# A change to a kernel

A Trainium2 kernel in raw Bass. Each change is traced through the code before it is run; then its result is given, and at the end why.

## The inputs

The reference program's inputs, by name, type and shape:

~~~text
x: float32 [10000, 512]
src: int32 [5000]
dst: int32 [5000]
edge_attr_20: float32 [5000, 20]
edge_attr_3: float32 [5000, 3]
edge_weight: float32 [5000]
L0_gnn_W: float32 [3, 512, 512]
L0_gnn_b: float32 [3, 512]
L0_gnn_gamma: float32 [3, 512]
L0_gnn_beta: float32 [3, 512]
L1_gnn_W_in2f_s: float32 [128, 128]
L1_gnn_W_in2f_v: float32 [128, 128]
L1_gnn_Wf1: float32 [20, 128]
L1_gnn_bf1: float32 [128]
L1_gnn_Wf2: float32 [128, 768]
L1_gnn_bf2: float32 [768]
L1_gnn_W1_s: float32 [256, 128]
L1_gnn_W1_v: float32 [256, 128]
L1_gnn_W2_s: float32 [128, 128]
L1_gnn_W2_v: float32 [128, 128]
~~~

## The kernel

This version passes the check below. Parts that the changes do not touch are left out, as marked.

~~~python
from contextlib import ExitStack
import numpy as np
import concourse.bass as bass
from concourse import mybir
F32, F32R = mybir.dt.float32, mybir.dt.float32r
BF16, I32 = mybir.dt.bfloat16, mybir.dt.int32
ALU, ACT, AX = mybir.AluOpType, mybir.ActivationFunctionType, mybir.AxisListType
P = 128
BN_EPS = LN_EPS = 1e-5
LOG2 = float(np.log(2.0))
Y0 = float(1.0 / np.sqrt(4.0 * np.pi))
Y1_SCALE = float(np.sqrt(3.0 / (4.0 * np.pi)))
# ... lines 13 to 16 left out
    def __init__(self, engine, sem, base=0):
        self.engine, self.sem, self.base, self.n = engine, sem, base, 0
# ... lines 19 to 22 left out
class Machine:
    def __init__(self, nc, ctx, n_nodes, n_edges, d):
        self.nc, self.ctx = nc, ctx
        self.N, self.E, self.D = n_nodes, n_edges, d
# ... lines 27 to 30 left out
        self.ET = -(-n_edges // P)
# ... lines 32 to 43 left out
    def sb(self, name, shape, dt=F32):
        return self.ctx.enter_context(self.nc.sbuf_tensor(name, shape, dt))
    def ps(self, name, shape, dt=F32):
        return self.ctx.enter_context(self.nc.psum_tensor(name, shape, dt))
    def sem(self, name):
        self.counters.append(self.nc.alloc_semaphore(name=name))
        return self.counters[-1]
# ... lines 51 to 60 left out
    def tile(self, b, j):
        n = self.lanes(b)
        return 4 * self.nth(b) + j + (0 if self.kinds[b] == "E" else self.ET), n, j * n
def stage(function):
    def run(m, *args):
        m.counters = []
        function(m, *args)
        m.nc.clear_and_free_semaphores(m.counters)
        m.nc.all_engine_barrier()
    return run
def rows_from(table, row, partitions, tiles, stride, width, word=0, words=1):
    return bass.AP(table.tensor, table.offset + row * width + word,
                   [[width, partitions], [stride * width, tiles], [1, words]])
class Turn:
# ... lines 75 to 78 left out
    def slot(self, off, ring):
        return (self.s + off) % ring
    def round(self, off, ring):
        return self.group * (self.size // ring) + (self.s + off) // ring
# ... lines 83 to 92 left out
def ge(engine, sem, value):
    if not isinstance(value, int) or value > 0:
        engine.wait_ge(sem, value)
@stage
def order_edges(m, k, s, a):
    nc, ET, NC, C = m.nc, m.ET, m.NCOL, m.C
    G4 = ET // 4
    made, filled, packed = m.sem("ord_made"), m.sem("ord_filled"), m.sem("ord_packed")
    key_in = [m.sem(f"ord_key_in{i}") for i in range(2)]
    raw_in, par_in, end_in, plain_in = (m.sem(f"ord_{n}") for n in ("raw_in", "par_in", "end_in", "plain_in"))
    w_in = [m.sem(f"ord_w_in{i}") for i in range(2)]
    hot = [m.sem(f"ord_hot{i}") for i in range(2)]
    turned, turned_out, counted, pre_in, pre_ps = (m.sem(f"ord_{n}") for n in ("turned", "turned_out", "counted", "pre_in", "pre_ps"))
    root, inverses, vec, ranked_nodes = (m.sem(f"ord_{n}") for n in ("root", "inverses", "vec", "ranked_nodes"))
    new_ps, base, look_ps, looked, rank_ps, ranked = ([m.sem(f"ord_{n}{i}") for i in range(2)]
                                                      for n in ("new_ps", "base", "look_ps", "looked", "rank_ps", "ranked"))
    ends, flagged, lanes_hot, tiles_hot, sorted_ps, sorted_out, near_ps = (m.sem(f"ord_{n}") for n in ("ends", "flagged", "lanes_hot", "tiles_hot", "sorted_ps", "sorted_out", "near_ps"))
    srcs, ids, free, free_in, free_ps = (m.sem(f"ord_{n}") for n in ("srcs", "ids", "free", "free_in", "free_ps"))
    cols, colsT, colsT_out, rows_out = (m.sem(f"ord_{n}") for n in ("cols", "colsT", "colsT_out", "rows_out"))
    signs, signed, wt, whi, wlo = (m.sem(f"ord_{n}") for n in ("signs", "signed", "wt", "whi", "wlo"))
    listed = [m.sem(f"ord_listed{i}") for i in range(4)]
    CH = 10
    def weight_step(t, late):
        n, off = divmod(t - 4 - late, 4)
        return n if off == 0 and 0 <= n < 2 * C else None
    with nc.Block() as block:
        @block.sync
        def _(sp):
            sp.wait_ge(filled, 2)
            for i, key in enumerate((a.dst, a.src)):
                sp.dma_start(s.key[i][0:m.EP, :], key.rearrange("(p t) -> p t", t=ET)).then_inc(key_in[i], 16)
            for dst, src in zip(s.raw, (a.weight, a.attr3, a.attr20)):
                src = src if len(src.shape) == 2 else src.rearrange("(e o) -> e o", o=1)
                sp.dma_start(dst[0:m.EP, :], src.rearrange("(p t) w -> p (t w)", t=ET)).then_inc(raw_in, 16)
            with nc.allow_non_contiguous_dma(reason="parameters by partition, once"):
                for i, par in enumerate((a.b, a.gamma, a.beta)):
                    for layer in range(m.L):
                        sp.dma_start(k.param[:, i, layer * C:(layer + 1) * C],
                                     par[layer].rearrange("(c p) -> p c", p=P)).then_inc(par_in, 16)
# ... lines 132 to 135 left out
            for r in range(4):
                ge(sp, listed[r], 16 * (NC // 4))
            sp.dma_start(k.node_at[0:m.PPT, ET:2 * ET, :],
                         a.others[0:m.FREE, :].rearrange("(p t) w -> p t w", t=ET)).then_inc(plain_in, 16)
# ... lines 140 to 145 left out
            lo, hi = k.parts[0]
            sp.dma_start(k.sel[:, lo * P:hi * P], a.match_rows[lo * P:hi * P].rearrange("(o n) -> o n", o=1)
                         .to_broadcast([P, (hi - lo) * P])).then_inc(k.match_in[0], 16)
            sp.dma_start(own[:, lo * m.EPT:hi * m.EPT], a.own_rows[lo * m.EPT:hi * m.EPT].rearrange("(o n) -> o n", o=1)
                         .to_broadcast([P, (hi - lo) * m.EPT])).then_inc(k.own_in[0], 16)
            sp.wait_ge(plain_in, 16)
            sp.wait_ge(end_in, 16)
        @block.gpsimd
        def _(pool):
            nc.gpsimd.iota(k.count[:], [[1, P]], base=0, channel_multiplier=0,
                           allow_small_or_imprecise_dtypes=True).then_inc(made, 1)
            nc.gpsimd.memset(k.ident[:], 0.0).then_inc(packed, 1)
            nc.gpsimd.memset(k.ones[:], 1.0).then_inc(packed, 1)
            nc.gpsimd.iota(k.part[:], [[0, 1]], base=0, channel_multiplier=1,
                           allow_small_or_imprecise_dtypes=True).then_inc(made, 1)
            nc.gpsimd.iota(s.nodeid[:, :, 0], [[P, NC]], base=0, channel_multiplier=1).then_inc(made, 1)
            nc.gpsimd.iota(s.nodef[:], [[P, NC]], base=0, channel_multiplier=1,
                           allow_small_or_imprecise_dtypes=True).then_inc(made, 1)
            nc.gpsimd.memset(s.minus[:], -1).then_inc(made, 1)
            ge(pool, packed, 2)
            nc.gpsimd.affine_select(out=k.ident[:], in_=k.ident[:], compare_op=ALU.not_equal, fill=1.0,
                                    base=0, pattern=[[-1, P]], channel_multiplier=1).then_inc(made, 1)
            nc.gpsimd.affine_select(out=k.before[:], in_=k.ones[:], compare_op=ALU.is_gt, fill=0.0,
                                    base=0, pattern=[[1, P]], channel_multiplier=-1).then_inc(made, 1)
            nc.gpsimd.affine_select(out=k.after[:], in_=k.ones[:], compare_op=ALU.is_gt, fill=0.0,
                                    base=0, pattern=[[-1, P]], channel_multiplier=1).then_inc(made, 1)
            nc.gpsimd.memset(s.shift[:], 0.0).then_inc(packed, 1)
            nc.gpsimd.memset(s.first[:], 0.0).then_inc(packed, 1)
            nc.gpsimd.memset(k.node_at[:], SKIP).then_inc(made, 1)
            ge(pool, packed, 4)
            nc.gpsimd.affine_select(out=s.shift[:], in_=s.shift[:], compare_op=ALU.not_equal, fill=1.0,
                                    base=-1, pattern=[[-1, P]], channel_multiplier=1).then_inc(made, 1)
            nc.gpsimd.affine_select(out=s.first[:], in_=s.first[:], compare_op=ALU.not_equal, fill=1.0,
                                    base=-(P - 2), pattern=[[1, P]], channel_multiplier=P).then_inc(made, 1)
            ge(pool, made, 11)
            nc.gpsimd.affine_select(out=s.stay[:], in_=k.ident[:], compare_op=ALU.not_equal, fill=1.0,
                                    base=-(P - 2) * P - (P - 1), pattern=[[1, P]], channel_multiplier=P).then_inc(made, 1)
            nc.gpsimd.memset(k.payload[:].bitcast(F32), 1.0).then_inc(packed, 1)
            ge(pool, packed, 5)
            ge(pool, raw_in, 48)
            at_word = 2
            for piece, wide in zip(s.raw, (1, 3, 20)):
                nc.gpsimd.tensor_copy(k.payload[0:m.EP, :, at_word:at_word + wide].bitcast(F32),
                                      piece[0:m.EP, :].rearrange("p (t w) -> p t w", w=wide)).then_inc(packed, 1)
                at_word += wide
            ge(pool, key_in[1], 16)
            nc.gpsimd.tensor_copy(k.payload[:, :, 0], s.key[1][:]).then_inc(packed, 1)
            ge(pool, ranked_nodes, 1)
            ge(pool, flagged, 1)
            for c in range(NC):
                ge(pool, listed[c % 4], 16 * (c // 4))
                pool.indirect_dma_start(a.others, bass.IndirectOffsetOnAxis(ap=s.place_node[:, c:c + 1], axis=0),
                                        s.nodeid[:, c, :], None,
                                        bounds_check=m.N - 1, oob_is_err=False).then_inc(listed[c % 4], 16)
# ... lines 200 to 205 stand in the diff
            def heads(i):
                dve.wait_ge(key_in[i], 16)
                nc.vector.tensor_scalar(s.tmp[i][:], s.key[i][:], 7, None, ALU.logical_shift_right)
                v.link(nc.vector.tensor_scalar(s.tmp2[i][:], s.key[i][:], P - 1, None, ALU.bitwise_and))
                nc.vector.tensor_copy(s.colf[i][:], s.tmp[i][:])
                v.link(nc.vector.tensor_copy(s.lof[i][:], s.tmp2[i][:]))
                nc.vector.tensor_tensor(s.hot_col[i][:], k.count[:, 0:NC].unsqueeze(1).to_broadcast([P, ET, NC]),
                                        s.colf[i][:].unsqueeze(2).to_broadcast([P, ET, NC]), ALU.is_equal).then_inc(hot[i], 1)
                nc.vector.tensor_tensor(s.hot_lo[i][:], k.count[:].unsqueeze(1).to_broadcast([P, ET, P]),
                                        s.lof[i][:].unsqueeze(2).to_broadcast([P, ET, P]), ALU.is_equal).then_inc(hot[i], 1)
            def starts(i):
                nc.vector.tensor_tensor_scan(s.scan[i][:], k.ones[:, 0:NC], s.cnt[i][:], 0.0, ALU.mult, ALU.add)
                dve.wait_ge(pre_ps, i + 1)
                v.link(nc.vector.tensor_copy(s.pre[i][:], s.ps_look[i][:, 0:2]))
                nc.vector.scalar_tensor_tensor(s.base[i][0][:, 0:NC], s.scan[i][:], s.pre[i][:, 0:1], s.cnt[i][:],
                                               ALU.add, ALU.subtract).then_inc(base[i], 1)
            def advance(i, t):
                dve.wait_ge(new_ps[i], t + 1)
                dve.wait_ge(base[i], t + 1)
                ge(dve, look_ps[i], t)
                nc.vector.tensor_tensor(s.base[i][(t + 1) % 2][:, 0:NC], s.base[i][t % 2][:, 0:NC], s.ps_new[i][:, 0:NC],
                                        ALU.add).then_inc(base[i], 1)
            def looks(i, t):
                dve.wait_ge(look_ps[i], t + 1)
                ge(dve, looked[i], t - 1)
                nc.vector.scalar_tensor_tensor(s.junk[i][t % 2][:], s.ps_look[i][:, NC:2 * NC], 1.0, s.hot_col[i][:, t, :],
                                               ALU.mult, ALU.mult, accum_out=s.dinv[i][:, t:t + 1])
                if i == 0:
                    nc.vector.scalar_tensor_tensor(s.junk4[t % 2][:], s.ps_look[i][:, 2 * NC:3 * NC], 1.0, s.hot_col[i][:, t, :],
                                                   ALU.mult, ALU.mult, accum_out=s.tail[:, t:t + 1])
                nc.vector.scalar_tensor_tensor(s.junk2[i][t % 2][:], s.ps_look[i][:, 0:NC], 1.0, s.hot_col[i][:, t, :],
                                               ALU.mult, ALU.mult, accum_out=s.pos[i][:, t:t + 1]).then_inc(looked[i], 1)
# ... lines 238 to 246 left out
            nc.vector.tensor_scalar(s.unt[:], s.nodef[:], float(m.N), None, ALU.is_ge)
# ... lines 248 to 253 left out
            v.link(nc.vector.tensor_copy(s.cnt[0][:], s.ps_cnt[:, 0:NC]))
            nc.vector.tensor_reduce(s.rowsum[0][:, 0:1], s.cnt[0][:], axis=AX.X, op=ALU.add)
            v.link(nc.vector.tensor_tensor(s.unt[:], s.unt[:], s.cnt[0][:], ALU.add))
            v.link(nc.vector.tensor_scalar(s.unt[:], s.unt[:], 0.0, None, ALU.is_equal))
            nc.vector.tensor_reduce(s.rowsum[0][:, 1:2], s.unt[:], axis=AX.X, op=ALU.add).then_inc(pre_in, 1)
            v.link(nc.vector.tensor_tensor_scan(s.scan_u[:], k.ones[:, 0:NC], s.unt[:], 0.0, ALU.mult, ALU.add))
# ... lines 260 to 264 left out
            v.link(nc.vector.tensor_copy(s.cnt[1][:], s.ps_rank[0][:, 0:NC]))
# ... lines 266 to 268 left out
            v.link(nc.vector.scalar_tensor_tensor(s.flag[:], s.base[0][0][:, 0:NC], -1.0, s.flag[:], ALU.add, ALU.add))
            for table in s.base[0]:
                nc.vector.tensor_copy(table[:, 2 * NC:3 * NC], s.flag[:]).then_inc(ends, 1)
            nc.vector.memset(s.rowsum[1][:, 1:2], 0.0)
            nc.vector.tensor_reduce(s.rowsum[1][:, 0:1], s.cnt[1][:], axis=AX.X, op=ALU.add).then_inc(pre_in, 1)
            dve.wait_ge(root, 1)
            v.link(nc.vector.reciprocal(s.base[0][0][:, NC:2 * NC], s.std[:]))
            for other in (s.base[0][1], s.base[1][0], s.base[1][1]):
                nc.vector.tensor_copy(other[:, NC:2 * NC], s.base[0][0][:, NC:2 * NC]).then_inc(inverses, 1)
# ... lines 278 to 293 left out
            for i in range(2):
                dve.wait_ge(looked[i], ET)
# ... lines 296 to 336 left out
            v.link(nc.vector.scalar_tensor_tensor(s.last[:], keyf, float(m.N), s.last[:], ALU.is_lt, ALU.mult))
            v.link(nc.vector.tensor_scalar(s.last[:], s.last[:], s.lanes[:, 0:1], None, ALU.mult))
            v.link(nc.vector.tensor_scalar(s.freef[:], s.last[:], -1.0, s.lanes[:, 0:1], ALU.mult, ALU.add))
            nc.vector.tensor_reduce(s.frees[:, 0:1], s.freef[:], axis=AX.X, op=ALU.add).then_inc(free_in, 1)
# ... lines 341 to 351 left out
            nc.vector.tensor_copy(k.node_at[:, 0:ET, 0], s.nodes[:]).then_inc(ids, 1)
# ... lines 353 to 357 left out
            nc.vector.tensor_copy(k.node_at[:, 0:ET, 1], s.leaves[:]).then_inc(ids, 1)
            v.link(nc.vector.scalar_tensor_tensor(s.srt_src[:], s.leaves[:], -MARK, s.srt_src[:], ALU.mult, ALU.add))
            v.link(nc.vector.tensor_scalar(s.srt_src[:], s.srt_src[:], float(m.N - 1), None, ALU.min))
# ... lines 361 to 374 left out
        def _(pe):
            def counts(i):
                pe.wait_ge(hot[i], 2)
                for t in range(ET):
                    c = nc.tensor.matmul((s.ps_cnt, s.ps_rank[0])[i][:, 0:NC], s.hot_lo[i][:, t, :], s.hot_col[i][:, t, :],
                                         start=(t == 0), stop=(t == ET - 1))
                c.then_inc(counted, 1)
            def turn(i, q):
# ... lines 383 to 385 left out
                for x in range(4):
                    t = nc.tensor.transpose(s.ps_t[0:NC, (4 + x) * P:(5 + x) * P], s.hot_col[i][:, 4 * q + x, :], k.identb[:])
                t.then_inc(turned, 1)
# ... lines 389 to 392 left out
            def new(i, t):
                ge(pe, base[i], t + 1 if t else 0)
                nc.tensor.matmul(s.ps_new[i][:, 0:NC], s.hot_lo[i][:, t, :], s.hot_col[i][:, t, :],
                                 start=True, stop=True).then_inc(new_ps[i], 1)
            def rank(i, t):
# ... lines 398 to 401 left out
                nc.tensor.matmul(s.ps_rank[i][:, 0:P], s.col_turned[i][0:NC, at], s.col_turned[i][0:NC, at], start=False, stop=False)
                nc.tensor.matmul(s.ps_rank[i][:, 0:P], k.identb[:], s.mask[:], start=False, stop=True).then_inc(rank_ps[i], 1)
            def look(i, t):
                pe.wait_ge(base[i], t + 1)
                ge(pe, looked[i], t)
# ... lines 407 to 422 left out
            for t in range(ET):
# ... lines 424 to 428 left out
                if t % 2 == 1 and t // 4 + 2 < G4:
# ... lines 430 to 451 left out
            pe.wait_ge(looked[0], ET)
# ... lines 453 to 457 left out
        def _(act):
            def evict(i, q):
                at = slice(4 * q * P, 4 * (q + 1) * P)
                act.wait_ge(turned, 2 * q + i + 1)
                nc.scalar.copy(s.lo_turned[i][:, at], s.ps_t[:, 0:4 * P])
                nc.scalar.copy(s.col_turned[i][0:NC, at], s.ps_t[0:NC, 4 * P:8 * P])
# ... lines 464 to 470 left out
            for t in range(ET):
# ... lines 472 to 476 left out
                if t % 2 == 1 and t // 4 + 2 < G4:
# ... lines 478 to 484 left out
                n = weight_step(t, 1)
                if n is not None:
                    act.wait_ge(wt, n + 1)
                    nc.scalar.copy(k.whi[n // C][:, n % C, :], s.ps_cnt[:]).then_inc(whi, 1)
            for i in range(2):
                act.wait_ge(colsT, i + 1)
                nc.scalar.copy(s.colT[:, i, :], (s.ps_look[1], s.ps_new[1])[i][0:ET, 0:P]).then_inc(colsT_out, 1)
            act.wait_ge(whi, 2 * C)
            act.wait_ge(colsT_out, 2)
@stage
def graph_layers(m, k, f, a, table, x_rows, z):
    nc, C, D, NB, ET, NE, EPT, L = m.nc, m.C, m.D, m.NB, m.ET, m.NE, m.EPT, m.L
    names = ("vec", "var", "root", "factor", "diag", "spread", "trow", "signed", "wt", "whi", "wlo", "w_in",
             "turned", "edge_x", "plain_x", "act_x", "shifted", "relued", "weighted", "merged", "carried", "joined",
             "hi", "lo", "product", "copied", "counted", "back", "rows", "zero", "tabled", "cont")
    x = {n: m.sem(f"gcn_{n}") for n in names}
# ... lines 501 to 512 stand in the diff
        return 4 * m.lanes(b)
    def ring_g(layer, i):
        if layer == 0:
            return f.G[i % 4], g_in[i % 4], 16 * (i // 4 + 1)
        n = (layer - 1) * ET + i
        return f.H[i % 8], h_in[i % 8], 16 * (n // 8 + 1)
    def each_turn(body, layer):
        for t in range(-5, NB):
            body(layer, t)
    def ends(layer, t):
        return t == NB - 1 and layer < L - 1
    with nc.Block() as block:
        @block.sync
        def _(sp):
            def load(g):
                b, h = g % NB, g - NB
                layer = g // NB
# ... lines 530 to 532 left out
            def tables(i):
                lo, hi = k.parts[i]
                own = k.own_row[:].rearrange("p t n -> p (t n)")
                sp.dma_start(k.sel[:, lo * P:hi * P], a.match_rows[lo * P:hi * P].rearrange("(o n) -> o n", o=1)
                             .to_broadcast([P, (hi - lo) * P])).then_inc(k.match_in[i], 16)
                sp.dma_start(own[:, lo * EPT:hi * EPT], a.own_rows[lo * EPT:hi * EPT].rearrange("(o n) -> o n", o=1)
                             .to_broadcast([P, (hi - lo) * EPT])).then_inc(k.own_in[i], 16)
            def body(layer, t):
                if layer == 0 and runs(t + 2):
                    for j in range(4):
                        n = 4 * (t + 2) + j
                        sp.wait_ge(r_in[n % 8], 16 * (n // 8 + 1))
                        sp.dma_start(x_rows[t + 2, :, j, :], f.R[n % 8][:]).then_inc(r_out[n % 8], 16)
# ... lines 546 to 554 left out
            for r in range(8):
                sp.wait_ge(r_out[r], 16 * (NB // 2))
            sp.dma_start(f.raw[:], a.W[2].rearrange("(c p) f -> p c f", p=P)).then_inc(x["w_in"], 16)
            for layer in range(1, L):
                each_turn(body, layer)
            for q in range(2):
                sp.wait_ge(kept[q], 16 * (L * NB // 2))
        @block.gpsimd
        def _(pool):
            def gather(layer, b, j):
                i = 4 * m.nth(b) + j
                buffer, sem, _ = ring_g(layer, i)
                if layer > 0 and i % 8 == 7:
                    pool.wait_ge(x["spread"], layer)
                ge(pool, x["merged"], layer * ET + i - (3 if layer == 0 else 7))
                pool.indirect_dma_start(buffer[:], None, a.x if layer == 0 else table[layer - 1],
                                        bass.IndirectOffsetOnAxis(ap=k.srci[:, i:i + 1], axis=0)).then_inc(sem, 16)
            def place(b, j):
                i = m.tile(b, j)[0]
                pool.indirect_dma_start(k.node_at[:, i, :], None, a.others,
                                        bass.IndirectOffsetOnAxis(ap=k.free_row[:, i:i + 1], axis=0),
# ... lines 576 to 585 stand in the diff
                                        bounds_check=m.N - 1, oob_is_err=False).then_inc(r_in[n % 8], 16)
            def leave(layer, b, j):
                i = m.tile(b, j)[0]
                pool.wait_ge(x["rows"], 4 * (layer * NB + b) + j + 1)
                pool.indirect_dma_start(table[layer], bass.IndirectOffsetOnAxis(ap=k.node_at[:, i, 0:1], axis=0), f.rows[j][:], None,
                                        bounds_check=m.N - 1, oob_is_err=False).then_inc(put[j], 16)
            def weigh(layer, b, h):
                g, o = layer * NB + b, m.nth(b)
                pool.wait_ge(x["act_x"], C * (g - NB) + 2 * h + 2)
                view = f.X[g % 3][:, 2 * h:2 * h + 2, 0:4 * EPT]
                nc.gpsimd.tensor_tensor(view, view, k.own_row[:, 4 * o:4 * o + 4, :].rearrange("p t n -> p (t n)")
                                        .unsqueeze(1).to_broadcast([P, 2, 4 * EPT]), ALU.mult).then_inc(x["weighted"], 1)
            def body(layer, t):
                for j in range(4):
                    if layer == 0 and runs(t + 3):
                        own(t + 3, j)
                    ahead = 3 if layer == 0 else 4
# ... lines 603 to 610 left out
                    if layer == 1 and m.plain(t):
                        i = 4 * m.nth(t) + j
                        ge(pool, sent[j % 2], 16 * (i // 2))
                        pool.indirect_dma_start(a.by_src, bass.IndirectOffsetOnAxis(ap=k.place_src[:, i:i + 1], axis=0),
                                                k.payload[:, i, :], None).then_inc(sent[j % 2], 16)
            for layer in range(L):
# ... lines 617 to 622 left out
                if layer == 0:
                    pool.wait_ge(x["turned"], 4 * NB)
                    for r in range(8):
                        pool.wait_ge(r_out[r], 16 * (NB // 2))
# ... lines 627 to 629 left out
        def _(dve):
# ... lines 631 to 645 left out
            def build(o):
                part = [i for i, (lo, hi) in enumerate(k.parts) if lo <= min(4 * o + 4, ET - 1) < hi][0]
                dve.wait_ge(k.match_in[part], 16)
# ... lines 649 to 694 left out
            def weighted_x(b, j):
                i = 4 * m.nth(b) + j
                dve.wait_ge(x["turned"], 4 * b + j + 1)
                ge(dve, x["lo"], C * (b - 2))
                dve.wait_ge(k.own_in[[lo <= i < hi for lo, hi in k.parts].index(True)], 16)
# ... lines 700 to 703 left out
            def body(layer, t):
# ... lines 705 to 737 left out
                    if m.edges(t + 2) and not (layer > 0 and t == 0):
                        merge(layer, t + 2, j)
                    if late and j in (1, 2):
                        merge(layer, 2, 2 * j - 2)
                        merge(layer, 2, 2 * j - 1)
                    if late and j == 2:
                        for c in range(C):
                            join(layer, 2, c)
                        for c in range(C):
                            low(layer, 2, c)
                if ends(layer, t):
                    low(layer + 1, 0, C - 1)
                if layer == 0 and m.edges(t + 3):
                    build(m.nth(t + 3))
                if layer == 1 and 0 <= t - 4 < C:
                    q = t - 4
# ... lines 754 to 760 stand in the diff
            for layer in range(L):
                each_turn(body, layer)
            dve.wait_ge(x["counted"], C * NB * L)
        @block.scalar
        def _(act):
            s = k.bn
            def high(layer, b, c):
                g, n = layer * NB + b, cols(b)
                if m.edges(b):
                    act.wait_ge(x["joined"], C * (layer * NE + m.nth(b)) + c + 1)
                elif layer == 0:
                    act.wait_ge(x["plain_x"], 4 * m.nth(b) + 4)
                else:
                    act.wait_ge(x["act_x"], C * (g - NB) + c + 1)
                ge(act, x["product"], C * (g - 1))
                if layer == 0:
# ... lines 777 to 782 left out
            def plain(b, j):
                _, n, col = m.tile(b, j)
                act.wait_ge(x["turned"], 4 * b + j + 1)
# ... lines 786 to 808 left out
            def rows(layer, b, j):
# ... lines 810 to 812 left out
                nc.scalar.copy(f.rows[j][0:n, :], f.ps_c[j % 2][0:n, :]).then_inc(x["rows"], 1)
            def turn_0(layer):
                for j in range(4):
                    if j == 0:
                        rows(layer - 1, NB - 1, 0)
                        rows(layer - 1, NB - 1, 1)
# ... lines 819 to 823 left out
                    if j == 0:
                        rows(layer - 1, NB - 1, 2)
                        rows(layer - 1, NB - 1, 3)
# ... lines 827 to 834 left out
            def body(layer, t):
# ... lines 836 to 851 left out
                for j in range(4):
# ... lines 853 to 859 left out
                    if layer < L - 1 and runs(t - 1):
                        rows(layer, t - 1, j)
                    if ends(layer, t):
                        relu(layer + 1, 0, j)
                        high(layer + 1, 0, j)
                    if j == 0 and layer > 0 and runs(t + 2) and m.plain(t + 1):
                        relu(layer, t + 2, 2)
                        relu(layer, t + 2, 3)
                    if m.edges(t + 1):
                        for c in ((), (), (), range(C))[j] if late else (range(0, 2), range(2, 4), (), ())[j]:
                            high(layer, t + 1, c)
                    if layer > 0 and m.edges(t + 3):
                        source(layer, t + 3, j)
                if layer == 1 and t == 2:
                    act.wait_ge(x["w_in"], 16)
                    for c in range(C):
                        nc.scalar.activation(f.raw[:, c, :], f.raw[:, c, :], ACT.Copy,
                                             scale=k.sgn[:, 2 * C + c:2 * C + c + 1]).then_inc(x["signed"], 1)
                if layer == 1 and 0 <= t - 4 < C:
# ... lines 879 to 885 stand in the diff
        def _(pe):
            def merge(layer, b, j):
                i = 4 * m.nth(b) + j
                n = layer * ET + i
                buffer, sem, full = ring_g(layer, i)
                if layer == 0:
                    pe.wait_ge(sem, full)
                    pe.wait_ge(x["tabled"], i + 1)
                else:
                    pe.wait_ge(x["relued"], n - ET + 1)
                ge(pe, x["carried"], n - 1)
                for c in range(C):
                    o = nc.tensor.matmul(f.ps_m[i % 2][:, c * P:(c + 1) * P], buffer[:, c * P:(c + 1) * P],
                                         k.sel[:, i * P:(i + 1) * P], start=True, stop=True)
                o.then_inc(x["merged"], 1)
            def products(layer, b, j):
# ... lines 902 to 912 left out
            def back(layer, b, j):
# ... lines 914 to 917 left out
                ge(pe, x["rows"], 4 * g + j - 1)
# ... lines 919 to 921 left out
            def turn_in(b, j):
                n = 4 * b + j
                pe.wait_ge(r_in[n % 8], 16 * (n // 8 + 1))
# ... lines 925 to 927 left out
                for c in range(C):
                    o = nc.tensor.transpose(f.ps_x[j % 2][:, c * P:(c + 1) * P], f.R[n % 8][:, c * P:(c + 1) * P], k.ident[:])
                o.then_inc(x["turned"], 1)
# ... lines 931 to 966 left out
def finish_gcn(m, k, f, a, z_in, x_rows, x2_dram, out_dram, prep):
    nc, C, D, NB, L = m.nc, m.C, m.D, m.NB, m.L
    names = ("vec", "var", "root0", "factor", "act_x", "turned", "summed", "moments", "root1", "small", "var2", "root2",
# ... lines 970 to 984 left out
    with nc.Block() as block:
        @block.sync
        def _(sp):
# ... lines 988 to 991 left out
            def keep(b):
                q = m.nth(b) % 2
                sp.wait_ge(x["normed"], 4 * (b + 1))
                rows = x2_dram[4 * m.nth(b) * P:4 * (m.nth(b) + 1) * P, :].rearrange("(t p) f -> p t f", p=P)
                sp.dma_start(rows, f.x2[q][:]).then_inc(kept[q], 16)
            for b in range(3, NB):
                sp.wait_ge(x["turned"], 4 * (b - 2))
# ... lines 999 to 1011 left out
        def _(pool):
            def body(t):
                for j in range(4):
                    if runs(t):
# ... lines 1016 to 1020 left out
                        pool.indirect_dma_start(out_dram, bass.IndirectOffsetOnAxis(ap=k.node_at[:, i, 0:1], axis=0), f.out[n % 8][:], None,
                                                bounds_check=m.N - 1, oob_is_err=False).then_inc(put[n % 8], 16)
# ... lines 1023 to 1026 left out
        def _(dve):
            v = Steps(dve, x["vec"])
            prep.zero(dve)
            v.link(nc.vector.tensor_copy(f.leaves[:], k.node_at[:, :, 1]))
# ... lines 1031 to 1042 left out
            def body(t):
# ... lines 1044 to 1056 left out
                if runs(t + 2):
                    b, q = t + 2, (t + 2) % 2
                    for j in range(4):
                        n, lanes = 4 * b + j, m.tile(b, j)[1]
                        dve.wait_ge(x_in[b % 4], 16 * (b // 4 + 1))
                        dve.wait_ge(x["turned"], n + 1)
# ... lines 1063 to 1129 left out
        def _(pe):
            def body(t):
                if t == 4:
                    prep.tensor_first(pe)
                if runs(t + 2):
                    b = t + 2
                    pe.wait_ge(x["act_x"], C * (b + 1))
                    for j in range(4):
# ... lines 1138 to 1141 left out
                        o.then_inc(x["turned"], 1)
                prep.tensor_turn(pe, t)
            each_turn(body)
class EdgePrep:
# ... lines 1146 to 1153 left out
    def begin(self):
        names = ("zeroed", "loaded", "came", "rows", "own", "squares", "root", "wt", "wps", "wout", "wprod", "staged",
                 "turned", "tout", "hps", "absd", "relu", "diag", "spread", "keys", "exp", "log", "made")
# ... lines 1157 to 1166 left out
    def load(self, sp):
        m, l, s = self.m, self.l, self.s
        with m.nc.allow_non_contiguous_dma(reason="one word of each sorted row, small weights"):
            sp.dma_start(l.edges[:], self.sorted[0:m.EPAD, :].rearrange("(t p) w -> p t w", p=P)).then_inc(s["rows"], 16)
# ... lines 1171 to 1183 left out
    def zero(self, dve):
        self.m.nc.vector.memset(self.l.Wf1[:], 0.0).then_inc(self.s["zeroed"], 1)
    def vector_early(self, dve, t):
# ... lines 1187 to 1194 left out
        if t.s % 2 == 0:
            nc.vector.tensor_copy(l.fst[q][:, :, 0:self.nbr],
                                  l.pay[:, bass.ds(4 * g, 4), self.f_in:self.f_in + self.nbr]).then_inc(s["staged"], 1)
        else:
            dve.wait_ge(s["turned"], g + 1)
            nc.vector.tensor_copy(l.fT[q][:], k.ps_b[q][:, 0:P]).then_inc(s["tout"], 1)
            ge(dve, s["spread"], g - 1)
            nc.vector.tensor_tensor(l.diag[q][:], k.ident[:].unsqueeze(1).to_broadcast([P, 4, P]),
                                    l.skey[:, bass.ds(4 * g, 4)].unsqueeze(2).to_broadcast([P, 4, P]),
                                    ALU.mult).then_inc(s["diag"], 1)
    def hidden(self, dve, g, q):
        l, s = self.l, self.s
        dve.wait_ge(s["absd"], g + 1)
        self.m.nc.vector.tensor_scalar(l.hT[:, bass.ds(4 * P * g, 4 * P)], self.k.ps_c[q][:], l.bf1[:, 0:1], 0.0,
# ... lines 1209 to 1222 left out
    def first(self, dve):
        m, nc, l, s = self.m, self.m.nc, self.l, self.s
        v = Steps(dve, s["own"])
        dve.wait_ge(s["rows"], 16)
        v.link(nc.vector.tensor_copy(l.skey[:], l.edges[:, :, 0]))
        v.link(nc.vector.tensor_scalar(l.src[:], l.edges[:, :, 0], m.N - 1, None, ALU.min))
        v.link(nc.vector.tensor_copy(l.end[:], l.edges[:, :, 1]))
        v.link(nc.vector.memset(l.rows[:, 0:4], -1.0))
# ... lines 1231 to 1234 left out
    def coefficients(self, dve):
        m, nc, k, l, s, ET = self.m, self.m.nc, self.k, self.l, self.s, self.m.ET
# ... lines 1237 to 1239 left out
        nc.vector.tensor_reduce(l.n2[:], l.yv[:], axis=AX.X, op=ALU.add).then_inc(s["squares"], 1)
# ... lines 1241 to 1255 left out
    def leave(self, act, g, q):
        nc, l, s, k = self.m.nc, self.l, self.s, self.k
        act.wait_ge(s["hps"], g + 1)
        nc.scalar.activation(l.big[:, bass.ds(4 * P * g, 4 * P)], k.ps_c[q][:], ACT.Abs, bias=l.bf1[:, 0:1]).then_inc(s["absd"], 1)
        act.wait_ge(s["spread"], g + 1)
        nc.scalar.copy(l.rows[:, bass.ds(4 * P * g + 4, 4 * P)], k.ps_a[q][:]).then_inc(s["keys"], 1)
# ... lines 1262 to 1290 left out
    def tensor_turn(self, pe, t):
# ... lines 1292 to 1295 left out
        if t % 2 == 0:
            pe.wait_ge(s["staged"], g + 1)
            ge(pe, s["tout"], g - 1)
            nc.tensor.transpose(k.ps_b[q][:, 0:P], l.fst[q][:].rearrange("p a b -> p (a b)"), k.ident[:]).then_inc(s["turned"], 1)
# ... lines 1300 to 1310 left out
def messages(m, k, l, x2_dram, out_dram, by_src, ends_dram):
    nc, ET, D, EPAD = m.nc, m.ET, m.D, m.EPAD
    RG, RX, GS = l.RG, l.RX, 4
    NG = ET // GS
    names = ("dot", "turned", "xT", "filt", "filt_in", "maps", "msg", "proj", "part", "wide", "same", "sums", "s_out", "v_out",
# ... lines 1316 to 1319 left out
    raw, own_in, put = ([m.sem(f"msg_{n}{r}") for r in range(4)] for n in ("raw", "own_in", "put"))
# ... lines 1321 to 1324 left out
    def tile(t):
        return slice(P * t, P * (t + 1))
# ... lines 1327 to 1333 left out
    with nc.Block() as block:
# ... lines 1335 to 1357 left out
        def _(pool):
            def gather(b):
                ge(pool, s["turned"], b - RG + 1)
                pool.indirect_dma_start(l.G[b % RG][:], None, x2_dram,
                                        bass.IndirectOffsetOnAxis(ap=l.end[:, b:b + 1], axis=0)).then_inc(got[b % RG], 16)
            def own(b):
                pool.wait_ge(raw[b % 4], 32 * (b // 4 + 1))
                pool.wait_ge(s["s2"], b + 1)
                ge(pool, own_in[b % 4], 16 * (b // 4))
                pool.indirect_dma_start(l.X[b % RX][:], None, out_dram,
                                        bass.IndirectOffsetOnAxis(ap=l.src[:, b:b + 1], axis=0),
                                        compute_op=ALU.add).then_inc(own_in[b % 4], 16)
            def scatter(b):
                pool.wait_ge(s["normed"], b + 1)
                ge(pool, put[b % 4], 16 * (b // 4))
                pool.indirect_dma_start(out_dram, bass.IndirectOffsetOnAxis(ap=l.row[:, b:b + 1], axis=0), l.X[b % RX][:], None,
                                        bounds_check=m.N - 1, oob_is_err=False).then_inc(put[b % 4], 16)
# ... lines 1375 to 1389 left out
            pool.indirect_dma_start(l.b_own[:], None, out_dram,
                                    bass.IndirectOffsetOnAxis(ap=l.b_src[:, 0:1], axis=0)).then_inc(s["b_own"], 16)
            pool.wait_ge(s["b_own"], 16)
            each_turn(body)
            for r in range(4):
                pool.wait_ge(own_in[r], 16 * (ET // 4))
            pool.wait_ge(s["b_act"], 6)
            pool.indirect_dma_start(out_dram, bass.IndirectOffsetOnAxis(ap=l.b_row[:, 0:1], axis=0), l.b_x[:], None,
                                    bounds_check=m.N - 1, oob_is_err=False).then_inc(s["b_got"], 16)
# ... lines 1399 to 1402 left out
        def _(pe):
            def turn(b):
# ... lines 1405 to 1413 left out
                nc.tensor.transpose(x0T, l.G[r][:, 0:P], k.ident[:]).then_inc(s["turned"], 1)
# ... lines 1415 to 1474 left out
        def _(act):
            nc.scalar.preload_act_table_set("natural_log_exp_and_others")
            def xT(b):
                q = b % 2
                act.wait_ge(s["turned"], b + 1)
# ... lines 1480 to 1553 left out
        def _(dve):
            v = Steps(dve, s["vec"])
            def dot(b, i):
                r, q = b % RG, b % 2
                x = l.G[r][:, P:D].rearrange("p (c i) -> p i c", i=3)[:, i, :]
                if i == 0:
                    dve.wait_ge(got[r], 16 * (b // RG + 1))
                    ge(dve, s["turned"], b - 1)
# ... lines 1562 to 1566 left out
            def same(b):
                ge(dve, s["sums"], b - 1)
                nc.vector.tensor_scalar(l.same[b % 2][:], l.rows[:, P * b + 4:P * (b + 1) + 4], l.skey[:, b:b + 1],
# ... lines 1570 to 1592 left out
            def stats(b):
                dve.wait_ge(own_in[b % 4], 16 * (b // 4 + 1))
# ... lines 1595 to 1610 left out
            def indices():
# ... lines 1612 to 1614 left out
                before = l.rows[:, 3:3 + EPAD].rearrange("p (t n) -> p t n", n=P)[:, :, 0]
# ... lines 1616 to 1619 left out
                nc.vector.tensor_scalar(l.b_srcf[:], l.edgef[:, 0:1], float(m.N - 1), None, ALU.min)
# ... lines 1621 to 1627 left out
                v.link(nc.vector.tensor_scalar(l.more[:, 0:1], l.skey[:, ET - 1:ET], l.rows[:, m.E + 3:m.E + 4], None, ALU.min))
# ... lines 1629 to 1659 left out
            heads = l.rows[0:ET, 4:4 + EPAD].rearrange("p (t n) -> p t n", n=P)[:, :, 0]
# ... lines 1661 to 1690 left out
def build(nc, a, net, out):
    n_nodes, d = a.x.shape
    n_edges, = a.src.shape
    with ExitStack() as whole:
        m = Machine(nc, whole, n_nodes, n_edges, d)
        m.L = a.W.shape[0]
        ET, NC, EPAD, C = m.ET, m.NCOL, m.EPAD, m.C
        width = 6 + a.attr20.shape[1]
        z = [m.dram(f"z{i}", [m.NB, P, C * m.COLS]).rearrange("b p (c n) -> b p c n", c=C) for i in range(2)]
        table = [m.dram(f"rows{i}", [n_nodes, d]) for i in range(2)]
# ... lines 1701 to 1707 left out
        k.ident, k.ones = (m.sb(n, [P, P]) for n in ("ident", "ones"))
        k.part, k.eps = m.sb("part", [P, 1]), m.sb("eps", [P, 1])
        bn = k.bn = Bag()
        bn.mv = m.sb("bn_mv", [P, C, 2])
        bn.std, bn.mean, bn.scale, bn.shift = (m.sb(f"bn_{n}", [P, C]) for n in ("std", "mean", "scale", "shift"))
        k.param = m.sb("param", [P, 3, m.L * C])
        k.sgn, k.gabs, k.bsg, k.bog = (m.sb(f"par_{n}", [P, m.L * C]) for n in ("sgn", "gabs", "bsg", "bog"))
        k.stat = m.sb("stat", [P, C, 6 * m.NB])
        k.node_at = m.sb("node_at", [P, 2 * ET, 2], I32)
        k.parts = ((0, 5), (5, 17), (17, ET))
        k.match_in, k.own_in = ([nc.alloc_semaphore(name=f"tab_{n}{i}") for i in range(3)] for n in ("match", "own"))
        a.match_rows, a.own_rows = m.dram("match_rows", [EPAD]), m.dram("own_rows", [ET * m.EPT])
        with ExitStack() as graph:
            m.ctx = graph
            k.whi, k.wlo = ([m.sb(f"{n}{i}", [P, C, d], F32R) for i in range(2)] for n in ("whi", "wlo"))
            k.sel, k.cont, k.own_row = m.sb("sel", [P, EPAD]), m.sb("cont", [P, ET, P], BF16), m.sb("own_row", [P, ET, m.EPT])
# ... lines 1724 to 1729 stand in the diff
                two = lambda n, shape, dt=F32: [m.sb(f"ord_{n}{i}", shape, dt) for i in range(2)]
                k.before, k.after, k.count = (m.sb(n, [P, P]) for n in ("before", "after", "count"))
# ... lines 1732 to 1738 stand in the diff
                area = m.sb("ord_area", [P, 2 * EPAD])
                turned = area[:].bitcast(BF16)
                s.lo_turned = [turned[:, i * EPAD:(i + 1) * EPAD] for i in range(2)]
                s.col_turned = [turned[:, (2 + i) * EPAD:(3 + i) * EPAD] for i in range(2)]
                s.words = area[:, 0:4 * ET * ET].rearrange("p (t w n) -> p t w n", t=ET, w=4)
                s.hot_tile = area[:, 4 * ET * ET:5 * ET * ET].rearrange("p (t n) -> p t n", t=ET)
                s.junk, s.junk2, s.junk3 = ([two(f"{n}{i}_", shape) for i in range(2)]
                                            for n, shape in (("junk", [P, NC]), ("junkb", [P, NC]), ("junkc", [P, P])))
                s.cnt, s.rowsum, s.pre, s.scan = two("cnt", [P, NC]), two("rowsum", [P, 2]), two("pre", [P, 2]), two("scan", [P, NC])
                s.scan_u, s.unt, s.std, s.nodef = (m.sb(f"ord_{n}", [P, NC]) for n in ("scan_u", "unt", "std", "nodef"))
                s.nodeid, s.place_node = m.sb("ord_nodeid", [P, NC, 2], I32), m.sb("ord_place_node", [P, NC], I32)
                s.base = [two(f"base{i}_", [P, (3 - i) * NC]) for i in range(2)]
                s.junk4, s.flag = two("junkd", [P, NC]), m.sb("ord_flag", [P, NC])
                s.tail, s.leaves = m.sb("ord_tail", [P, ET]), m.sb("ord_leaves", [P, ET])
                s.minus, s.minus1 = m.sb("ord_minus", [P, 2], I32), m.sb("ord_minus1", [P, 1])
                s.lanes, s.lane127 = m.sb("ord_lanes", [P, 1]), m.sb("ord_lane127", [P, 1])
# ... lines 1755 to 1758 left out
                s.rawW = [flat[:, i * C * d:(i + 1) * C * d].rearrange("p (c f) -> p c f", c=C) for i in range(2)]
                s.turni, s.tilei = m.sb("ord_turni", [P, ET], I32), m.sb("ord_tilei", [P, ET], I32)
                s.turnf, s.tilef, s.lanef, s.norm, s.srt_src, s.weight, s.own, s.ekey, s.last, s.freef, s.fscan, s.match, s.nodes = (
                    m.sb(f"ord_{n}", [P, ET]) for n in ("turnf", "tilef", "lanef", "norm", "srt_src", "weight", "own", "ekey",
                                                        "last", "freef", "fscan", "match", "nodes"))
                s.srt, s.colT = m.sb("ord_srt", [P, ET + 1]), m.sb("ord_colT", [ET, 2, P])
                s.frees, s.fpre = m.sb("ord_frees", [P, 1]), m.sb("ord_fpre", [P, 1])
                s.ps_t = m.ps("ord_ps_t", [P, 1024], BF16)
                s.ps_cnt = m.ps("ord_ps_cnt", [P, 512])
                s.ps_new, s.ps_look, s.ps_rank = ([m.ps(f"ord_ps_{n}{i}", [P, 512]) for i in range(2)] for n in ("new", "look", "rank"))
                order_edges(m, k, s, a)
            with ExitStack() as part:
                m.ctx = part
                f = Bag()
                f.X = [m.sb(f"X{i}", [P, C, m.COLS]) for i in range(3)]
                f.yhi, f.ylo = ([m.sb(f"{n}{i}", [P, C, m.COLS], F32R) for i in range(2)] for n in ("yhi", "ylo"))
# ... lines 1775 to 1781 stand in the diff
                f.trow = m.sb("trow", [P, d])
                f.V = m.sb("V", [P, 4, C, m.EPT])
                f.carry = [m.sb(f"carry{i}", [P, C]) for i in range(2)]
                f.ps_m, f.ps_b, f.ps_c, f.ps_x = ([m.ps(f"ps_{n}{i}", [P, 512]) for i in range(2)] for n in "mbcx")
                graph_layers(m, k, f, a, table, x_rows, z)
        m.ctx = whole
        l = Bag()
        l.edges = m.sb("l_edges", [P, ET, width], I32)
        l.pay = l.edges[:].bitcast(F32)
        l.rows, l.hT = m.sb("l_rows", [P, EPAD + 4]), m.sb("l_hT", [P, EPAD])
        l.skey, l.next, l.more, l.rowf = (m.sb(f"l_{n}", [P, ET]) for n in ("skey", "next", "more", "rowf"))
        l.src, l.end, l.row, l.nexti = (m.sb(f"l_{n}", [P, ET], I32) for n in ("src", "end", "row", "nexti"))
        l.Ws, l.Wv, l.W2s = (m.sb(f"l_{n}", [P, P]) for n in ("Ws", "Wv", "W2s"))
        l.W1s, l.Wvv = (m.sb(f"l_{n}", [P, 2, P]) for n in ("W1s", "Wvv"))
        l.Wf2 = m.sb("l_Wf2", [P, 4 * P])
        l.bf1, l.bf, l.Wf2c = m.sb("l_bf1", [P, 1]), m.sb("l_bf", [P, 4]), m.sb("l_Wf2c", [P, 4, P])
# ... lines 1798 to 1815 left out
        with ExitStack() as part:
# ... lines 1817 to 1821 left out
            two = lambda n, shape: [m.sb(f"l_{n}{q}", shape) for q in range(2)]
            l.same, l.dot = (two(n, [P, P]) for n in ("same", "dot"))
            l.part, l.filt = two("part", [P, 2 * P]), two("filt", [P, 4, P])
            l.xT, l.msg, l.wide = two("xT", [P, 5, P]), two("msg", [P, 6, P]), two("wide", [P, 3, P])
            l.mag, l.soft = two("mag", [P, 4 * P]), two("soft", [P, 4 * P])
            l.st, l.mv = two("st", [P, 6]), m.sb("l_mv", [P, ET, 2])
# ... lines 1828 to 1859 left out
~~~

## The check

Each version is built for the chip and then run in the instruction-level simulator with its race detector on. The run must end, and the outputs must be finite and agree with the reference within bounds. A version can fail by a data race, a semaphore race, a deadlock, NaN or inf, wrong values, a read of memory that it has not written, or a refusal by the build. The simulator fills memory that was never written with NaN and refuses most reads of bytes that still belong to an earlier tile.

## Change 1, to the kernel above

~~~diff
--- before.py
+++ after.py
@@ -200,6 +200,15 @@
             for r in range(4):
                 ge(pool, listed[r], 16 * (NC // 4))
             ge(pool, packed, 9)
+            for i in range(2):
+                ge(pool, looked[i], ET)
+                ge(pool, new_ps[i], ET - 1)
+            ge(pool, turned, 2 * G4)
+            ge(pool, plain_in, 16)
+            for n in range(8):
+                i = m.tile(n // 4, n % 4)[0]
+                pool.indirect_dma_start(k.ring[:, n, :], None, a.x, bass.IndirectOffsetOnAxis(ap=k.node_at[:, i, 0:1], axis=0),
+                                        bounds_check=m.N - 1, oob_is_err=False).then_inc(k.r_in[n], 16)
         @block.vector
         def _(dve):
             v = Steps(dve, vec)
@@ -501,12 +510,12 @@
     g_in = [m.sem(f"gcn_g_in{i}") for i in range(4)]
     h_in = [m.sem(f"gcn_h_in{i}") for i in range(8)]
     z_got = [m.sem(f"gcn_z_got{i}") for i in range(3)]
-    r_in, r_out = ([m.sem(f"gcn_{n}{i}") for i in range(8)] for n in ("r_in", "r_out"))
+    r_in, r_out = k.r_in, [m.sem(f"gcn_r_out{i}") for i in range(8)]
     id_in = [m.sem(f"gcn_id_in{i}") for i in range(2)]
     kept = [m.sem(f"gcn_kept{i}") for i in range(2)]
     put = [m.sem(f"gcn_put{i}") for i in range(4)]
     sent = [m.sem(f"gcn_sent{i}") for i in range(2)]
-    m.counters += k.match_in + k.own_in
+    m.counters += k.match_in + k.own_in + k.r_in
     def runs(b):
         return 0 <= b < NB
     def cols(b):
@@ -576,10 +585,10 @@
                                         bounds_check=m.N - 1, oob_is_err=False).then_inc(id_in[m.nth(b) % 2], 16)
             def own(b, j):
                 i, n = m.tile(b, j)[0], 4 * b + j
+                if n < 8:
+                    return
                 if m.edges(b):
                     pool.wait_ge(id_in[m.nth(b) % 2], 64 * (m.nth(b) // 2 + 1))
-                if n < 8:
-                    pool.wait_ge(x["zero"], n + 1)
                 ge(pool, x["turned"], n - 7)
                 ge(pool, r_out[n % 8], 16 * (n // 8))
                 pool.indirect_dma_start(f.R[n % 8][:], None, a.x, bass.IndirectOffsetOnAxis(ap=k.node_at[:, i, 0:1], axis=0),
@@ -754,7 +763,7 @@
                     dve.wait_ge(x["whi"], q + 1)
                     nc.vector.tensor_tensor(k.wlo[0][:, q, :], f.ps_x[q % 2][:], k.whi[0][:, q, :].bitcast(F32),
                                             ALU.subtract).then_inc(x["wlo"], 1)
-            for spare in f.R + f.rows:
+            for spare in f.rows:
                 nc.vector.memset(spare[:], 0.0).then_inc(x["zero"], 1)
             nc.vector.memset(k.cont[:, 0, :], 0.0).then_inc(x["cont"], 1)
             v.link(nc.vector.memset(f.carry[0][:], 0.0))
@@ -879,7 +888,7 @@
                     q = t - 4
                     act.wait_ge(x["wt"], q + 1)
                     nc.scalar.copy(k.whi[0][:, q, :], f.ps_x[q % 2][:]).then_inc(x["whi"], 1)
-            act.wait_ge(x["zero"], 12)
+            act.wait_ge(x["zero"], 4)
             for layer in range(L):
                 each_turn(body, layer)
         @block.tensor
@@ -1724,6 +1733,8 @@
             k.flag, k.srt, k.weight = (m.sb(n, [P, ET]) for n in ("flag", "srt", "weight"))
             k.srci, k.free_row, k.place_src = (m.sb(n, [P, ET], I32) for n in ("srci", "free_row", "place_src"))
             k.payload = m.sb("payload", [P, ET, width], I32)
+            k.ring = m.sb("R", [P, 8, d])
+            k.r_in = [nc.alloc_semaphore(name=f"rows_in{i}") for i in range(8)]
             with ExitStack() as part:
                 m.ctx = part
                 s = Bag()
@@ -1732,7 +1743,8 @@
                 k.identb = m.sb("identb", [P, P], BF16)
                 s.key, s.tmp, s.tmp2 = (two(n, [P, ET], I32) for n in ("key", "tmp", "tmp2"))
                 s.keyf, s.lof, s.colf, s.rank, s.pos, s.dinv = (two(n, [P, ET]) for n in ("keyf", "lof", "colf", "rank", "pos", "dinv"))
-                s.hot_col = two("hot_col", [P, ET, NC], BF16)
+                s.hot_col = [k.ring[:, 4 * i:4 * i + 4, :].rearrange("p r f -> p (r f)")[:, 0:ET * NC // 2].bitcast(BF16)
+                             .rearrange("p (t n) -> p t n", n=NC) for i in range(2)]
                 s.hot_lo = [m.sb("ord_hot_lo", [P, ET, P], BF16), k.cont]
                 s.hot_loT = [k.sel, m.sb("ord_hot_loT", [P, EPAD])]
                 s.hot_lane = s.hot_loT[1][:].rearrange("p (t n) -> p t n", n=P)
@@ -1775,7 +1787,7 @@
                 f.aggT = [m.sb(f"aggT{i}", [P, C, m.COLS]) for i in range(2)]
                 f.rows = [m.sb(f"rows_out{i}", [P, d]) for i in range(4)]
                 f.G = [m.sb(f"G{i}", [P, d]) for i in range(4)]
-                ring = m.sb("R", [P, 8, d])
+                ring = k.ring
                 f.R = [ring[:, i, :] for i in range(8)]
                 f.H = f.G + f.R[0:4]
                 f.diag, f.raw = f.R[3].rearrange("p (c n) -> p c n", c=C), ring[:, 4:8, :]
~~~

### Trace

1. Hunks, in order.
 - Pool tail of `order_edges`: waits on `looked`, `new_ps`, `turned`, `plain_in`, then eight indirect gathers from `a.x` into `k.ring[:, n, :]`, each adding 16 to `k.r_in[n]`.
 - `graph_layers` names: `r_in` becomes `k.r_in`; those semaphores join `m.counters`.
 - `own`: returns for `n < 8`; the wait on `x["zero"]` goes.
 - DVE start: the memset to zero of `f.R` goes; only `f.rows` (4 buffers) stays.
 - ACT: the `zero` wait goes from 12 to 4.
 - Allocation: `k.ring` ("R", `[P, 8, d]`) and 8 semaphores in the graph scope.
 - `s.hot_col` becomes two bf16 views over ring slots 0-3 and 4-7.
 - `ring = k.ring` in the layers part.

2. Shape of the `hot_col` views. With C=4 and d=512, four slots hold 2048 words per partition. The slice `[0:ET * NC // 2]` as bf16 gives ET*NC elements, and the rearrange to `(t n)` agrees. The slots are contiguous, so `(r f)` merges. `turn` transposes slices `[P, NC]` in bf16 with `k.identb`, unchanged in dtype. The operands stay legal.

3. Do the gathers overwrite `hot_col` while it is still read? Readers printed: `counts`, `new`, `turn` on PE, and `looks` on DVE. `looked[i]` reaches ET after the last `looks`, and its increment sits on the last of the DVE reads of each t. `new_ps[i]` at ET-1 fits `new` for t = 0..ET-2, the advances that have a successor. `turned` gets one per (i, q), so 2*G4 covers all transposes. `counts` comes before `counted`, on which the first base and hence every `looks` depends; PE matmuls also complete in program order. `rank` reads `col_turned`, in `area`. No printed reader is left open; some DVE lines between 296 and 336 are left out.

4. Can the new Pool waits hang? They stand at the end of the Pool stream, after `packed` 9. `plain_in` is raised by the SP DMA, which waits for `listed`, issued by Pool before. `looked`, `new_ps`, `turned` come from PE and DVE, and what those need from Pool printed above is already issued. No cycle appears in the printed lines.

5. Index readiness: for plain tiles `m.tile` gives i >= ET, and `node_at[0:m.PPT, ET:2 * ET, :]` is filled by the `plain_in` DMA. If batch 0 or 1 were an edge batch, the removed `id_in` wait would matter. `kinds` is not printed; the layer code treats batch 2 as the first special merge (`merge(layer, 2, ...)`), and `high(layer + 1, 0, j)` right after `relu(layer + 1, 0, j)` fits a plain batch 0. Batch 1 is undecided by the lines shown, but consistent with plain.

6. Semaphores: `k.r_in[n]` gets 16 from the early gather, then 16 for n+8 and so on; `turn_in` waits `16 * (n // 8 + 1)`, so 16 for n=0..7 and 32 for n=8..15. `r_in` is not in `order_edges`' counters, so no clear there touches it. `graph_layers` clears it after its use. `zero` now gets 4 increments from `f.rows`, and ACT waits for 4: the count agrees.

7. Which partitions of a ring slot does the gather write? The memset `nc.gpsimd.memset(k.node_at[:], SKIP)` covers all 128 partitions, and the plain load writes only `0:m.PPT`. The gather has `bounds_check=m.N - 1, oob_is_err=False`, so SKIP lanes leave their ring bytes alone. So partitions PPT..127 of slots 0-7 keep what was there. Formerly `for spare in f.R + f.rows` put 0.0 there, and `own` waited `x["zero"], n + 1` so that this zero came first.

8. Is anything else a writer of those bytes? `hot_col` writes all 128 partitions, but only ET*NC/2 words of each half. Can that cover 2048 words? It needs ET*NC = 4096. `s.words` and `hot_tile` need 5*ET*ET <= 2*EPAD = 256*ET, so ET <= 51. ET is a multiple of 4 (G4), and of such values those dividing 4096 are at most 32, which would need NC >= 128. Nodes fit in 2*ET tiles of at most 128 lanes, so NC is about 2*ET at most, 64 for ET=32. So the tail of slots 3 and 7, at least, is not covered; with ET=32 and NC=32, 512 words are covered, which is slot 0 and slot 4 only. Slots 1-3 and 5-7 then have no writer in lanes PPT..127. `k.ring` is a new tensor, and no other printed line writes a slot before `turn_in` first takes it.

9. Is PPT below 128? Its value is not printed. The slice `0:m.PPT`, the count `n = self.lanes(b)`, the copy `f.rows[j][0:n, :]` and the former zeroing all treat a tile as having fewer lanes than partitions. With PPT = 128 for plain batches the zeroing of R would have had little purpose. Partial lanes are the reading the code supports.

10. Who reads those lanes? `turn_in`: `nc.tensor.transpose(f.ps_x[j % 2][:, c * P:(c + 1) * P], f.R[n % 8][:, c * P:(c + 1) * P], k.ident[:])` takes all 128 partitions. For n=1, c=0 lanes PPT..127 hold the simulator's NaN. The Trainium skill's page on TensorE gives a transpose as `out = in.T @ identity`; as a product NaN times 0 spreads to every column, also those of valid lanes, and as a pure move it still puts NaN in the columns from PPT on. SP also stores `f.R[n % 8][:]` whole to `x_rows`. For n=0 the leftover lanes hold pairs of bf16 0/1, finite as fp32, so the first bad slot would be 1.

11. Could a later line keep NaN out? `plain` takes n lanes of the transposed columns, so under a pure move the NaN columns might be dropped; lines 786-808 are left out. Yet the store to `x_rows` and the PE operand hold NaN in either case, and slot reuse at n=8 leaves lanes not gathered as they were.

12. Space: the ring moves from the layers part to the graph scope, 16 KiB during ordering, while two `hot_col` tensors of 2*ET*NC bytes each leave. The total cannot be formed from the printed lines.

13. Weighing: ordering, counts and semaphores hold in the printed lines. The removed zero fill of R is the one fault, independent of the schedule if plain tiles have fewer than 128 lanes: the first transposes take lanes nobody wrote. The NaN fill should surface as NaN on the way to the result; classing it as an unwritten read is the near alternative. The forecast is a failure by NaN.

Verdict before the run: it produces NaN or inf (chance of passing: 22 in 100).

### Result

The version produced NaN or inf.

~~~text
NonfiniteError: R has 2240 nan elements, 3.41796875%
~~~

## Trying a fix

Steps 7 and 8 found this fault. R is `k.ring`; 2240 NaN at 3.41796875% makes 65536 elements, one `[P, d]` slot with d = 512, as the SP store `f.R[n % 8][:]` reads. Likely that is 5 idle lanes times 448 uncovered words.

~~~diff
--- before.py
+++ after.py
@@ -205,4 +205,6 @@
                 ge(pool, new_ps[i], ET - 1)
             ge(pool, turned, 2 * G4)
+            nc.gpsimd.memset(k.ring[:], 0.0).then_inc(packed, 1)
+            ge(pool, packed, 10)
             ge(pool, plain_in, 16)
             for n in range(8):
~~~

The memset fills all lanes of the eight slots after the waits that end the reads of `hot_col`, and the gathers start only once it is complete, so idle lanes hold zero as before the change. The printed increments of `packed` come to 9, so the new one makes 10, ordered after those 9. No space is added. What remains is a fault the NaN hid, such as a batch 1 that is not plain. Chance of passing: 85 in 100.

The patched version passed the check.

The run confirms that filling `k.ring` before the gathers removes the NaN; the patched version was not run on a chip. The patch cures the fault and keeps the early gathers, but each now waits for a fill of eight whole slots, words already written through `s.hot_col` included. With a fill of the uncovered tail alone, the idle lanes would keep the finite words of `s.hot_col`, and whether those may reach a result rests on left-out lines. "5 idle lanes times 448" guesses at left-out sizes; 7 times 320 fits too.

## Why change 1 failed

The check's rule decides: memory never written is NaN, and a bounds-checked gather writes no skipped lane. Before the change, the DVE loop over `f.R + f.rows` zeroed each slot, and `own` waited for `x["zero"]` before its first gather there. `s.hot_col` writes nothing past its end in each half of the ring, so it does not replace that fill. What the chip would hold there is not shown, and whether it reaches valid outputs hangs on left-out lines.

The trace in hindsight. Steps 7 and 8 decided it with the lost zero fill, the skipped lanes and an alias that leaves words of the ring unwritten.

Step 8's example of ET=32 and NC=32 is sound arithmetic but does not fit the checked sizes: `hot_col` would end exactly at a slot's edge, so any slot with NaN would have whole lanes of it, and the count in the message is no multiple of 512. The slot that was read is partly covered. Which one it is the message does not name, so step 10's "the first bad slot would be 1" is not confirmed, nor that the transpose for n=1 reads NaN.

Step 9's doubt is settled: NaN left in a gathered slot means that skipped lanes exist. Step 5, on batch 1, and step 11 rest on left-out lines, and steps 3 and 4 lean on them in part. The passing run showed no second fault.

To carry over. When a change removes a zero fill, look for another writer of every byte that the fill covered and that a later reader takes. Count the exact extent of any alias, and leave out the lanes that a bounds-checked gather skips.
